# A change to a kernel

A Trainium2 kernel in Tile for eight cores. Each change is traced through the code before it is run; then its result is given, and at the end why.

## The inputs

From the reference program:

~~~python
kernel_name = 'mk_flamingo_gated_d1_seqx_r8_65349a'
~~~

The reference program's inputs, by name, type and shape, before any split over the cores:

~~~text
x: bfloat16 [32, 128, 128]
ctx_1024: bfloat16 [32, 128, 128]
mask_BxS2_ff0: bfloat16 [32, 128]
g_xattn: bfloat16 [1]
g_ffn: bfloat16 [1]
L0_xattn_wq: bfloat16 [128, 128]
L0_xattn_bq: bfloat16 [128]
L0_xattn_wk: bfloat16 [128, 128]
L0_xattn_bk: bfloat16 [128]
L0_xattn_wv: bfloat16 [128, 128]
L0_xattn_bv: bfloat16 [128]
L0_xattn_wo: bfloat16 [128, 128]
L0_xattn_bo: bfloat16 [128]
L0_ffn_gate_w: bfloat16 [128, 8]
L0_ffn_w1: bfloat16 [8, 128, 512]
L0_ffn_w3: bfloat16 [8, 128, 512]
L0_ffn_w2: bfloat16 [8, 512, 128]
~~~

## The kernel

This version passes the check below.

~~~python
from contextlib import ExitStack
import numpy as np
import ml_dtypes
import concourse.bass as bass
from concourse import mybir
from concourse.libnrt import PhysicalAddress, get_dma_mask_from_physical, logical_to_physical_core_id
AX = ("core_a", "core_b", "hbm")
BF = mybir.dt.bfloat16
F32 = mybir.dt.float32
U32 = mybir.dt.uint32
ALU = mybir.AluOpType
ACT = mybir.ActivationFunctionType
NB, S, D, H, DK, E, F = 4, 128, 128, 16, 8, 8, 512
NC = F // 128
def input_shard_spec():
    return {"x": (AX, None, None), "ctx_1024": (AX, None, None), "mask_BxS2_ff0": (AX, None)}
def send_mask(src, dst):
    full = get_dma_mask_from_physical(src, dst)
    engines = [i for i in range(16) if full >> i & 1]
    if len(engines) > 8:
        engines = engines[::2]
    return sum(1 << i for i in engines)
def constants():
    i = np.arange(128)
    window = (np.abs(i[:, None] - i[None, :]) <= 32) | (i[:, None] < 16) | (i[None, :] < 16)
    neg = np.where(window, 0.0, -1e30)
    cb = np.concatenate([np.eye(128), neg, window], 1).astype(ml_dtypes.bfloat16)
    hm = ((i[:, None] // 8) % 4 == np.arange(4)[None, :]).astype(np.float32)
    io = np.tile(np.arange(8, dtype=np.float32), (128, 1))
    hb = (i[:, None] // 8 == np.arange(16)[None, :]).astype(np.float32)
    nf = (i[:, None] > 0).astype(np.float32)
    cf = np.concatenate([np.eye(128, dtype=np.float32), hm, io, hb, nf], 1).astype(np.float32)
    return cb, cf
class Plan:
    TABLE = 1.3
    def __init__(self, slots, hop=0.19):
        self.ops, self.slots, self.hop, self.log, self.done = [], slots, hop, [], set()
    def op(self, key, eng, us, deps, fn, acq=(), rel=(), lead=0.0, tab=None):
        self.ops.append((key, eng, us, tuple(deps), fn, tuple(acq), tuple(rel), lead, tab))
    def run(self, start):
        end, free, table = dict(start), {}, "E"
        pools = {t: [0.0] * n for t, n in self.slots.items()}
        users, need, ready = {}, {}, []
        for i, o in enumerate(self.ops):
            need[i] = sum(d not in end for d in o[3])
            for d in o[3]:
                users.setdefault(d, []).append(i)
            if not need[i]:
                ready.append(i)
        data = {i: max([end[d] + self.hop for d in self.ops[i][3]] + [0.0]) for i in ready}
        while ready:
            best = None
            for i in ready:
                key, eng, us, deps, fn, acq, rel, lead, tab = self.ops[i]
                t0 = max(free.get(eng, 0.0), data[i])
                if eng == "X":
                    t0 = data[i]
                if acq:
                    if len(pools[acq[0]]) < len(acq):
                        continue
                    t0 = max(t0, sorted(pools[acq[0]])[len(acq) - 1] + self.hop)
                rank = t0 - lead + (self.TABLE if tab and tab != table else 0.0)
                if best is None or (rank, i) < best[:2]:
                    best = (rank, i, t0)
            _, i, t0 = best
            ready.remove(i)
            key, eng, us, deps, fn, acq, rel, lead, tab = self.ops[i]
            if tab and tab != table:
                table, us = tab, us + self.TABLE
            for t in acq:
                pools[t].remove(min(pools[t]))
            if eng == "X":
                for e in "AV":
                    free[e] = max(free.get(e, 0.0), t0) + us
                end[key] = max(free["A"], free["V"])
            else:
                end[key] = free[eng] = t0 + us
            for t in rel:
                pools[t].append(end[key])
            for j in users.get(key, ()):
                need[j] -= 1
                if not need[j]:
                    ready.append(j)
                    data[j] = max(end[d] + self.hop for d in self.ops[j][3])
            self.log.append((t0, us, eng, key))
            fn()
            self.done.add(key)
        return end
def kernel(tc, ins, outs):
    nc = tc.nc
    out = outs[0]
    ov = out.rearrange("(r b) t d -> b t r d", b=NB)
    cb_np, cf_np = constants()
    cb_d, cf_d = nc.inline_tensor(cb_np, name="const_bf"), nc.inline_tensor(cf_np, name="const_f32")
    V, A, P, T, SP = nc.vector, nc.scalar, nc.gpsimd, nc.tensor, nc.sync
    with (
        tc.sbuf_pool(name="const", bufs=1) as cst,
        tc.sbuf_pool(name="work", bufs=16) as wk,
        tc.sbuf_pool(name="safe", bufs=1) as sf,
        tc.psum_pool(name="big", bufs=5) as pbig,
        tc.psum_pool(name="misc", bufs=3) as pmisc,
    ):
        def sb(shape, dt, name):
            return cst.tile(shape, dt, name=name)
        X = [sb([128, 2, D], BF, f"X{h}") for h in range(2)]
        C = sb([128, NB, D], BF, "C")
        IDB, MW, CF = sb([128, 128], BF, "IDB"), sb([128, 256], BF, "MW"), sb([128, 157], F32, "CF")
        NEG, WIN = MW[:, 0:128], MW[:, 128:256]
        WQ, WK, WV, WO = (sb([128, 128], BF, n) for n in ("WQ", "WK", "WV", "WO"))
        GW, MK = sb([128, 8], BF, "GW"), sb([128, NB], BF, "MK")
        BQ, BK, BV = (sb([128, 1], BF, n) for n in ("BQ", "BK", "BV"))
        BO, GG = sb([1, 128], BF, "BO"), sb([128, 2], BF, "GG")
        W1, W3 = sb([128, E, F], BF, "W1"), sb([128, E, F], BF, "W3")
        W2 = sb([128, E, NC, D], BF, "W2")
        BIG = sb([128, 1], F32, "BIG")
        HALF, ONES, warm = sb([128, 2], F32, "HALF"), sb([1, 128], BF, "ONES"), sb([128, 2], F32, "warm")
        V.memset(HALF[:], -0.5)
        V.memset(ONES[:], 1.0)
        V.memset(BIG[:], 1e9)
        V.memset(warm[:], 1.0)
        xv = ins["x"].rearrange("b t d -> t b d")
        SP.dma_start(out=X[0][:], in_=xv[:, 0:2])
        A.dma_start(out=C[:], in_=ins["ctx_1024"].rearrange("b t d -> t b d"))
        P.dma_start(out=BK[:], in_=ins["L0_xattn_bk"][:].unsqueeze(1))
        SP.dma_start(out=IDB[:], in_=cb_d[:, 0:128])
        A.dma_start(out=WK[:], in_=ins["L0_xattn_wk"][:])
        SP.dma_start(out=X[1][:], in_=xv[:, 2:4])
        P.dma_start(out=BQ[:], in_=ins["L0_xattn_bq"][:].unsqueeze(1))
        SP.dma_start(out=WQ[:], in_=ins["L0_xattn_wq"][:])
        SP.dma_start(out=MW[:], in_=cb_d[:, 128:384])
        P.dma_start(out=GG[:, 0:1], in_=ins["g_xattn"][:].unsqueeze(0).broadcast_to([128, 1]))
        P.dma_start(out=GG[:, 1:2], in_=ins["g_ffn"][:].unsqueeze(0).broadcast_to([128, 1]))
        P.tensor_tensor(warm[:], warm[:], HALF[:], ALU.pow)
        SP.dma_start(out=CF[:], in_=cf_d[:])
        SP.dma_start(out=WV[:], in_=ins["L0_xattn_wv"][:])
        SP.dma_start(out=MK[:], in_=ins["mask_BxS2_ff0"].rearrange("b s -> s b"))
        SP.dma_start(out=BV[:], in_=ins["L0_xattn_bv"][:].unsqueeze(1))
        SP.dma_start(out=WO[:], in_=ins["L0_xattn_wo"][:])
        SP.dma_start(out=BO[:], in_=ins["L0_xattn_bo"][:].unsqueeze(0))
        SP.dma_start(out=GW[:], in_=ins["L0_ffn_gate_w"][:])
        for lo in range(0, E, 2):
            es = slice(lo, lo + 2)
            SP.dma_start(out=W1[:, es], in_=ins["L0_ffn_w1"][es].rearrange("e d f -> d e f"))
            SP.dma_start(out=W3[:, es], in_=ins["L0_ffn_w3"][es].rearrange("e d f -> d e f"))
            SP.dma_start(out=W2[:, es], in_=ins["L0_ffn_w2"][es].rearrange("e (p c) d -> p e c d", c=NC))
        IDF, HM, IOT, HB, NF = CF[:, 0:128], CF[:, 128:132], CF[:, 132:140], CF[:, 140:156], CF[:, 156:157]
        G = [sb([128, 8, D], BF, f"G{b}") for b in range(NB)]
        A.activation(warm[:], HALF[:], ACT.Exp)
        for b in range(NB):
            V.memset(G[b][:], 0.0)
        CT, XT = sb([128, NB, 128], BF, "CT"), sb([128, NB, 128], BF, "XT")
        KT, QT = sb([128, NB, 128], BF, "KT"), sb([128, NB, 128], BF, "QT")
        QX, VX = sb([128, NB, 4, 128], BF, "QX"), sb([128, NB, H, DK + 1], BF, "VX")
        XN, VR = sb([128, NB, D], BF, "XN"), sb([128, NB, 128], BF, "VR")
        st, mv, rs = sb([128, NB, 6], F32, "st"), sb([128, NB, 2], F32, "mv"), sb([128, NB], F32, "rs")
        TG, EM, TGH = sb([128, 2], F32, "TG"), sb([128, NB], F32, "EM"), sb([128, 1], F32, "TGH")
        X1, BVB = sb([128, NB, D], F32, "XRES"), sb([128, 128], BF, "BVB")
        BR, WOF, GWF = sb([128, 128], F32, "BR"), sb([128, 128], F32, "WOF"), sb([128, 8], F32, "GWF")
        BQF = sb([128, 1], F32, "BQF")
        RD = sb([128, NB, H], F32, "RD")
        ACC, ACC2 = sb([128, NB, D], F32, "ACC"), sb([128, NB, D], F32, "ACC2")
        NT, GWT = sb([128, NB, 128], BF, "NT"), sb([128, NB, E], F32, "GWT")
        PT = [sb([128, 4, 4, 128], BF, f"PT{b}") for b in range(NB)]
        R = sb([128, NB, D], BF, "R")
        OA = [sb([128, H, DK], F32, f"OA{b}") for b in range(NB)]
        kmax, qmax, bound = sb([128, 1], F32, "kmax"), sb([128, 2], F32, "qmax"), sb([128, 1], F32, "bound")
        mok, mba, mbb = (sb([128, NB], F32, n) for n in ("mok", "mba", "mbb"))
        fits, fit = sb([1, 20], F32, "fits"), sb([1, 1], mybir.dt.int32, "fit")
        SCALE, SAFE = float(1.0 / np.sqrt(DK)), 75.0
        t = {}
        plan = Plan({"b": 5, "m": 3})
        op = plan.op
        def rstd(dst, var):
            P.tensor_scalar(dst, var, 1e-5, None, ALU.add)
            P.tensor_tensor(dst, dst, HALF[:, 0:dst.shape[1]], ALU.pow)
        def psum(key, pool, tag, shape, dt=F32):
            t[key] = pool.tile(shape, dt, name=key.rstrip("0123456789_"), tag=tag)
            return t[key]
        def bn(h):
            for b in (2 * h, 2 * h + 1):
                V.bn_stats(st[:, b], X[h][:, b - 2 * h])
            for b in (2 * h, 2 * h + 1):
                V.bn_aggr(mv[:, b], st[:, b])
        def xn(h):
            for b in (2 * h, 2 * h + 1):
                V.tensor_scalar(XN[:, b], X[h][:, b - 2 * h], mv[:, b, 0:1], rs[:, b:b + 1], ALU.subtract, ALU.mult)
        def xt(h):
            p = psum(f"xt{h}", pmisc, "m", [128, 2, 128], BF)
            for b in (2 * h, 2 * h + 1):
                T.transpose(p[:, b - 2 * h], XN[:, b], IDB[:])
        def qx(h):
            hb = slice(2 * h, 2 * h + 2)
            for v in range(4):
                V.tensor_scalar(QX[:, hb, v], QT[:, hb], HM[:, v:v + 1], None, ALU.mult)
        def qbias(h, hb):
            if h == 0:
                A.activation(QT[:, hb], t["q0"][:], ACT.Identity, bias=BQ[:])
            else:
                V.tensor_scalar(QT[:, hb], t["q1"][:], BQF[:], None, ALU.add)
        def ct():
            p = psum("ct", pmisc, "m", [128, NB, 128], BF)
            for b in range(NB):
                T.transpose(p[:, b], C[:, b], IDB[:])
        def vmm():
            p = psum("v", pbig, "b", [128, NB, 128])
            for b in range(NB):
                T.matmul(p[:, b], CT[:, b], WV[:], start=True, stop=True)
        def vx():
            V.tensor_tensor(VX[:, :, :, 0:DK], t["v"][:].rearrange("p b (h k) -> p b h k", h=H),
                            EM[:].unsqueeze(2).unsqueeze(3).broadcast_to([128, NB, H, DK]), ALU.mult)
        def brow():
            p = psum("br", pmisc, "m", [128, 128])
            T.matmul(p[:], BVB[:], WO[:], start=True, stop=False)
            T.matmul(p[:], ONES[:], BO[:], start=False, stop=True)
        op("BQF", "P", 0.12, ["bq"], lambda: P.tensor_copy(BQF[:], BQ[:]))
        op("bn0", "V", 0.62, ["x0"], lambda: bn(0), lead=0.5)
        op("rs0", "P", 0.95, ["bn0"], lambda: rstd(rs[:, 0:2], mv[:, 0:2, 1]))
        op("ct", "T", 0.43, ["c"], ct, ["m"], lead=0.3)
        op("CT", "V", 0.35, ["ct"], lambda: V.tensor_copy(CT[:], t["ct"][:]), (), ["m"], lead=0.2)
        op("k", "T", 0.45, ["CT", "wk"], lambda: T.matmul(psum("k", pbig, "b", [128, NB, 128])[:], WK[:], CT[:], start=True, stop=True), ["b"], lead=0.3)
        op("KT", "A", 0.57, ["k", "bk"], lambda: A.activation(KT[:], t["k"][:], ACT.Identity, bias=BK[:]), (), ["b"], lead=0.3)
        op("bn1", "V", 0.62, ["x1"], lambda: bn(1))
        op("xn0", "V", 0.45, ["rs0"], lambda: xn(0), lead=0.4)
        op("rs1", "P", 0.95, ["bn1"], lambda: rstd(rs[:, 2:4], mv[:, 2:4, 1]))
        for h in range(2):
            hb = slice(2 * h, 2 * h + 2)
            if h == 1:
                op("xn1", "V", 0.45, ["rs1"], lambda: xn(1), lead=0.3)
            op(f"xt{h}", "T", 0.25, [f"xn{h}"], lambda h=h: xt(h), ["m"], lead=0.4)
            op(f"XT{h}", "V", 0.2, [f"xt{h}"], lambda h=h, hb=hb: V.tensor_copy(XT[:, hb], t[f"xt{h}"][:]), (), ["m"], lead=0.4)
            op(f"q{h}", "T", 0.25, [f"XT{h}", "wq"], lambda h=h, hb=hb: T.matmul(psum(f"q{h}", pbig, "b", [128, 2, 128])[:], WQ[:], XT[:, hb], start=True, stop=True), ["b"], lead=0.4)
            op(f"QT{h}", "AV"[h], 0.36, [f"q{h}", "BQF" if h else "bq"], lambda h=h, hb=hb: qbias(h, hb), (), ["b"], lead=0.3)
            op(f"qx{h}", "V", 0.8, [f"QT{h}", "cf"], lambda h=h: qx(h), lead=0.4)
        X_ = mybir.AxisListType.X
        def mask_bad():
            P.tensor_scalar(mba[:], MK[:], -20.0, None, ALU.is_ge)
            P.tensor_scalar(mbb[:], MK[:], 9.0, None, ALU.is_le)
            P.tensor_tensor(mba[:], mba[:], mbb[:], ALU.mult)
            P.tensor_scalar(mbb[:], MK[:], -1000.0, NF, ALU.is_le, ALU.mult)
            P.tensor_tensor(mba[:], mba[:], mbb[:], ALU.add)
            P.tensor_scalar(mok[:], mba[:], -1.0, 1.0, ALU.mult, ALU.add)
        def bounds():
            p = psum("row", pmisc, "m", [1, 20])
            T.matmul(p[:, 0:16], bound[:], HB, start=True, stop=True)
            T.matmul(p[:, 16:20], BIG[:], mok[:], start=True, stop=True)
        op("mbad", "P", 1.2, ["mk", "cf"], mask_bad)
        op("kmax", "V", 0.6, ["KT"], lambda: V.reduce_max(kmax[:], KT[:].rearrange("p b t -> p (b t)"), X_, apply_absolute_value=True))
        for h in range(2):
            op(f"qmax{h}", "V", 0.34, [f"QT{h}"], lambda h=h: V.reduce_max(
                qmax[:, h:h + 1], QT[:, 2 * h:2 * h + 2].rearrange("p b t -> p (b t)"), X_, apply_absolute_value=True))
        op("bound", "V", 0.2, ["kmax", "qmax0", "qmax1"], lambda: V.scalar_tensor_tensor(
            bound[:], qmax[:, 0:1], qmax[:, 1:2], kmax[:], ALU.max, ALU.mult), lead=0.4)
        op("row", "T", 0.2, ["bound", "mbad"], bounds, ["m"], lead=0.4)
        op("fits", "V", 0.08, ["row"], lambda: V.tensor_scalar(fits[:], t["row"][:], SAFE / SCALE, None, ALU.is_le), (), ["m"], lead=0.4)
        op("fit", "V", 0.08, ["fits"], lambda: V.tensor_reduce(fit[:], fits[:], X_, ALU.min), lead=0.4)
        def safe_attention():
            def stile(name, shape, dt=F32):
                return sf.tile(shape, dt, name=name)
            kd, qd, vd = (tc.dram_tile([NB, 128, 128], BF, name=n) for n in ("safe_k", "safe_q", "safe_v"))
            A.dma_start(out=kd.rearrange("b c s -> c b s"), in_=KT[:])
            A.dma_start(out=qd.rearrange("b c s -> c b s"), in_=QT[:])
            A.dma_start(out=vd.rearrange("b s c -> s b c"), in_=VR[:])
            for b in range(NB):
                mk, qn = stile("s_mk", [128, 128], BF), stile("s_qn", [128, 128], BF)
                A.dma_start(out=mk[:], in_=ins["mask_BxS2_ff0"][b:b + 1].broadcast_to([128, 128]))
                A.dma_start(out=qn[:], in_=qd[b].rearrange("c s -> s c"))
                qs, add = stile("s_q", [128, H, DK]), stile("s_add", [128, 128])
                V.tensor_scalar(qs[:].rearrange("p h k -> p (h k)"), qn[:], SCALE, None, ALU.mult)
                V.scalar_tensor_tensor(add[:], NEG, 3.3e8, mk[:], ALU.mult, ALU.add)
                for u in range(2):
                    hs, cs = slice(8 * u, 8 * u + 8), slice(64 * u, 64 * u + 64)
                    kb = stile("s_kv", [128, 64, 128], BF)
                    A.dma_start(out=kb[:], in_=kd[b, cs].unsqueeze(0).broadcast_to([128, 64, 128]))
                    pr, s, o = stile("s_pr", [128, 8192]), stile("s_s", [128, 8, 128]), stile("s_o", [128, 8, DK])
                    mx, dn = stile("s_mx", [128, 8]), stile("s_dn", [128, 8])
                    ps = pr[:].rearrange("p (h s k) -> p h s k", h=8, s=128)
                    pv = pr[:].rearrange("p (h k s) -> p h k s", h=8, s=128)
                    V.tensor_tensor(ps, kb[:].rearrange("p (h k) s -> p h s k", h=8),
                                    qs[:, hs].unsqueeze(2).broadcast_to([128, 8, 128, DK]), ALU.mult)
                    V.tensor_reduce(s[:], ps, X_, ALU.add)
                    V.tensor_tensor(s[:], s[:], add[:].unsqueeze(1).broadcast_to([128, 8, 128]), ALU.add)
                    V.reduce_max(mx[:], s[:], X_)
                    V.tensor_tensor(s[:], s[:], mx[:].unsqueeze(2).broadcast_to([128, 8, 128]), ALU.subtract)
                    A.activation(s[:], s[:], ACT.Exp)
                    V.tensor_reduce(dn[:], s[:], X_, ALU.add)
                    V.reciprocal(dn[:], dn[:])
                    vb = stile("s_kv", [128, 128, 64], BF)
                    A.dma_start(out=vb[:], in_=vd[b, :, cs].unsqueeze(0).broadcast_to([128, 128, 64]))
                    V.tensor_tensor(pv, vb[:].rearrange("p s (h k) -> p h k s", h=8),
                                    s[:].unsqueeze(2).broadcast_to([128, 8, DK, 128]), ALU.mult)
                    V.tensor_reduce(o[:], pv, X_, ALU.add)
                    dst = OA[b][:, hs] if f"O{b}" in plan.done else VX[:, b, hs, 0:DK]
                    V.tensor_tensor(dst, o[:], dn[:].unsqueeze(2).broadcast_to([128, 8, DK]), ALU.mult)
        def guard():
            ok = nc.values_load(fit[0:1, 0:1], engines=(mybir.EngineType.Activation, mybir.EngineType.DVE, mybir.EngineType.SP))
            with tc.If(ok == 0, preferred_fallthrough_block=False):
                safe_attention()
                V.tensor_scalar(NEG, IDF, 1e30, -1e30, ALU.mult, ALU.add)
                V.memset(QX[:], 0.0)
                V.memset(VX[:, :, :, DK], 1.0)
                for b in range(NB):
                    for g in range(4):
                        if f"O{b}" in plan.done:
                            continue
                        if f"exp{b}{g}" in plan.done:
                            V.tensor_copy(PT[b][:, g], IDB[:].unsqueeze(1).broadcast_to([128, 4, 128]))
                        elif f"mask{b}{g}" in plan.done:
                            V.tensor_copy(t[f"s{b}_{g}"][:], NEG.unsqueeze(1).broadcast_to([128, 4, 128]))
        op("guard", "X", 0.4, ["fit", "O0", "VR", "VX", "VX1", "qx1"], guard)
        def smask(b, g):
            T.matmul(psum(f"s{b}_{g}", pbig, "b", [128, 4, 128])[:], IDB[:], NEG.unsqueeze(1).broadcast_to([128, 4, 128]), start=True, stop=False)
        def scores(b, gs):
            for g in gs:
                rows = slice(32 * g, 32 * g + 32)
                T.matmul(t[f"s{b}_{g}"][:], KT[rows, b], QX[rows, b], start=False, stop=True)
        def attn_ops(b):
            for h in range(2):
                gs = (2 * h, 2 * h + 1)
                for g in gs:
                    op(f"mask{b}{g}", "T", 0.43 if b == 0 else 0.25, ["neg"], lambda g=g: smask(b, g), ["b"])
                op(f"s{'ab'[h]}{b}", "T", 0.5 if b == 0 else 0.35, [f"mask{b}{g}" for g in gs] + [f"qx{b // 2}", "KT"],
                   lambda gs=gs: scores(b, gs), lead=0.5)
            for g in range(4):
                op(f"exp{b}{g}", "A", 0.48, [f"s{'aabb'[g]}{b}"], lambda g=g: A.activation(PT[b][:, g], t[f"s{b}_{g}"][:], ACT.Exp, scale=SCALE), (), ["b"], 0.2, "E")
        def attend_ops(b):
            w = {}
            def pv():
                fp = psum(f"fp{b}", pmisc, "m", [128, 512])
                w["o"] = fp[:, 0:144].rearrange("p (h k) -> p h k", h=H)
                w["ot"], w["w"], w["n"], w["l"] = fp[:, 144:272], fp[:, 272:400], fp[:, 0:128], fp[:, 400:408]
                for h in range(H):
                    T.matmul(w["o"][:, h], PT[b][:, h // 4, h % 4], VX[:, b, h], start=True, stop=True)
            def tile(n, shape, dt=F32):
                w[n] = wk.tile(shape, dt, name=n)
                return w[n][:]
            k = f"exp{b}3"
            def seq(name, eng, us, fn, extra=(), acq=(), rel=()):
                nonlocal k
                op(f"{name}{b}", eng, us, [k, *extra], fn, acq, rel, lead=0.3 - 0.03 * b)
                k = f"{name}{b}"
            seq("pv", "T", 0.42, pv, (["guard"] if b else []) + ["VX", "VX1", f"exp{b}0", f"exp{b}1", f"exp{b}2"], ["m"])
            seq("rd", "V", 0.17, lambda: V.reciprocal(RD[:, b], w["o"][:, :, DK]))
            seq("O", "V", 0.2, lambda: V.tensor_tensor(OA[b][:], w["o"][:, :, 0:DK], RD[:, b].unsqueeze(2).broadcast_to([128, H, DK]), ALU.mult))
            seq("ot", "T", 0.13, lambda: T.transpose(w["ot"], OA[b][:].rearrange("p h k -> p (h k)"), IDF), ["guard"])
            seq("OT", "V", 0.2, lambda: V.tensor_copy(tile("OT", [128, 128]), w["ot"]))
            seq("wo", "T", 0.26, lambda: T.matmul(w["w"], w["OT"][:], WOF[:], start=True, stop=True), ["WOF"])
            seq("x2", "V", 0.27, lambda: V.scalar_tensor_tensor(ACC[:, b], w["w"], TG[:, 0:1], X1[:, b], ALU.mult, ALU.add), ["X1"])
            seq("st", "V", 0.2, lambda: V.bn_stats(tile("st2", [128, 6]), ACC[:, b]))
            seq("mv", "V", 0.08, lambda: V.bn_aggr(tile("mv2", [128, 2]), w["st2"][:]))
            seq("r2", "P", 0.8, lambda: rstd(tile("rs2", [128, 1]), w["mv2"][:, 1:2]))
            seq("N2", "V", 0.26, lambda: V.tensor_scalar(tile("N2", [128, 128]), ACC[:, b], w["mv2"][:, 0:1], w["rs2"][:], ALU.subtract, ALU.mult))
            seq("n", "T", 0.13, lambda: T.transpose(w["n"], w["N2"][:], IDF))
            seq("NT", "V", 0.2, lambda: V.tensor_copy(NT[:, b], w["n"]))
            seq("NTF", "A", 0.17, lambda: A.copy(tile("NTF", [128, 128]), w["n"]))
            seq("l", "T", 0.15, lambda: T.matmul(w["l"], w["NTF"][:], GWF[:], start=True, stop=True), ["WOF"])
            seq("lg", "V", 0.08, lambda: V.tensor_copy(tile("lg", [128, 8]), w["l"]), (), (), ["m"])
            seq("top", "V", 0.08, lambda: V.max(tile("top", [128, 8]), w["lg"][:]))
            op(f"dl{b}", "P", 0.15, [k], lambda: P.tensor_tensor(tile("dl", [128, 1]), w["top"][:, 0:1], w["top"][:, 1:2], ALU.subtract))
            seq("idx", "V", 0.08, lambda: V.max_index(tile("idx", [128, 8], U32), w["top"][:], w["lg"][:]))
            seq("idf", "P", 0.13, lambda: P.tensor_copy(tile("idf", [128, 2]), w["idx"][:, 0:2]))
            op(f"th{b}", "A", 0.1, [f"dl{b}"], lambda: A.activation(tile("th", [128, 1]), w["dl"][:], ACT.Tanh, scale=0.5))
            def weights():
                ww = tile("ww", [128, 2])
                P.tensor_scalar(ww[:, 0:1], w["th"][:], 1.0, TGH[:], ALU.add, ALU.mult)
                P.tensor_tensor(ww[:, 1:2], TG[:, 1:2], ww[:, 0:1], ALU.subtract)
                P.tensor_scalar(tile("g0", [128, 8]), IOT, w["idf"][:, 0:1], ww[:, 0:1], ALU.is_equal, ALU.mult)
                P.tensor_scalar(tile("g1", [128, 8]), IOT, w["idf"][:, 1:2], ww[:, 1:2], ALU.is_equal, ALU.mult)
                P.tensor_tensor(GWT[:, b], w["g0"][:], w["g1"][:], ALU.add)
            seq("gw", "P", 1.35, weights, [f"th{b}", "TGH"])
        attn_ops(0)
        op("EM", "A", 0.1, ["mk"], lambda: A.activation(EM[:], MK[:], ACT.Exp), tab="E")
        op("TG", "A", 0.1, ["gg"], lambda: A.activation(TG[:], GG[:], ACT.Tanh))
        op("v", "T", 0.3, ["CT", "wv"], vmm, ["b"])
        op("VR", "A", 0.57, ["v"], lambda: A.copy(VR[:], t["v"][:]))
        op("VX", "V", 0.61, ["VR", "EM"], vx, (), ["b"])
        op("VX1", "P", 0.3, ["EM"], lambda: P.tensor_copy(VX[:, :, :, DK], EM[:].unsqueeze(2).broadcast_to([128, NB, H])))
        attn_ops(1)
        op("BVB", "P", 0.23, ["wo"], lambda: P.tensor_copy(BVB[:], BV[:].broadcast_to([128, 128])))
        op("WOF", "P", 0.4, ["wo", "gw"], lambda: (P.tensor_copy(WOF[:], WO[:]), P.tensor_copy(GWF[:], GW[:])))
        op("TGH", "P", 0.2, ["TG"], lambda: P.tensor_scalar(TGH[:], TG[:, 1:2], 0.5, None, ALU.mult))
        op("br", "T", 0.25, ["BVB"], brow, ["m"])
        op("BR", "V", 0.26, ["br", "TG"], lambda: V.tensor_scalar(BR[:], t["br"][:], TG[:, 0:1], None, ALU.mult), (), ["m"])
        op("X1", "P", 1.3, ["BR"], lambda: [P.tensor_tensor(X1[:, 2 * h:2 * h + 2], X[h][:], BR[:].unsqueeze(1).broadcast_to([128, 2, 128]), ALU.add) for h in range(2)])
        attend_ops(0)
        attn_ops(2)
        attend_ops(1)
        attn_ops(3)
        attend_ops(2)
        attend_ops(3)
        def expert_ops(b, e):
            w = {}
            w1v = W1[:, e].rearrange("d (p c) -> d c p", c=NC)
            w3v = W3[:, e].rearrange("d (p c) -> d c p", c=NC)
            def hmm(name, wv):
                w[name] = pbig.tile([128, NC, 128], F32, name=name, tag="b")
                for c in range(NC):
                    T.matmul(w[name][:, c], wv[:, c], NT[:, b], start=True, stop=True)
            def silu():
                w["sl"] = wk.tile([128, NC, 128], BF, name="sl")
                A.activation(w["sl"][:], w["h1"][:], ACT.Silu)
            def hh():
                w["hh"] = wk.tile([128, NC, 128], BF, name="hh")
                V.tensor_tensor(w["hh"][:], w["h3"][:], w["sl"][:], ALU.mult)
            def ymm():
                w["y"] = pmisc.tile([128, 128], F32, name="y", tag="m")
                for c in range(NC):
                    T.matmul(w["y"][:], w["hh"][:, c], W2[:, e, c], start=(c == 0), stop=(c == NC - 1))
            n = f"{b}{e}"
            op(f"h1{n}", "T", 0.27, [f"NT{b}", f"w1{e // 2}"], lambda: hmm("h1", w1v), ["b"], lead=0.0)
            op(f"h3{n}", "T", 0.27, [f"h1{n}", f"w3{e // 2}"], lambda: hmm("h3", w3v), ["b"], lead=0.0)
            op(f"sl{n}", "A", 0.48, [f"h1{n}"], silu, (), ["b"], 0.0, "S")
            op(f"hh{n}", "V", 0.6, [f"h3{n}", f"sl{n}"], hh, (), ["b"])
            op(f"y{n}", "T", 0.27, [f"hh{n}", f"w2{e // 2}"], ymm, ["m"])
            gw = GWT[:, b, e:e + 1]
            if e in (0, 2):
                op(f"z{n}", "V", 0.26, [f"y{n}", f"gw{b}"], lambda: V.scalar_tensor_tensor(ACC[:, b], w["y"][:], gw, ACC[:, b], ALU.mult, ALU.add), (), ["m"])
            elif e == 7:
                op(f"z{n}", "V", 0.26, [f"y{n}", f"S{b}"], lambda: V.scalar_tensor_tensor(R[:, b], w["y"][:], gw, ACC[:, b], ALU.mult, ALU.add), (), ["m"])
            else:
                def scaled():
                    w["ya"] = wk.tile([128, 128], F32, name="ya") if e > 1 else None
                    A.activation(w["ya"][:] if e > 1 else ACC2[:, b], w["y"][:], ACT.Copy, scale=gw)
                op(f"z{n}", "A", 0.25, [f"y{n}", f"gw{b}"], scaled, (), ["m"])
                if e > 1:
                    op(f"a{n}", "P", 0.41, [f"z{n}", f"z{b}1"], lambda: P.tensor_tensor(ACC2[:, b], ACC2[:, b], w["ya"][:], ALU.add))
            if e == 6:
                op(f"S{b}", "P", 0.41, [f"a{b}3", f"a{b}4", f"a{b}5", f"a{n}", f"z{b}0", f"z{b}2"], lambda: P.tensor_tensor(ACC[:, b], ACC[:, b], ACC2[:, b], ALU.add))
        with ExitStack() as stack:
            cc = None
            def open_collective():
                nonlocal cc
                cc = stack.enter_context(tc.collective(replica_groups=[list(range(8))], shared_outs=[g[:] for g in G], sems=NB))
            def send(b):
                for arm in tc.SwitchCoreId([mybir.EngineType.Pool]):
                    rank = arm.logical % 8
                    if rank == 0:
                        cc.wait_entry_barrier(synchronizes=[G[b][:]])
                        cc.wait_inc(cc.sems[b], 7 * 8, acquire=[G[b][:]])
                    else:
                        root = logical_to_physical_core_id(arm.logical - rank, arm.node_id_4, trn_type="TRN2")
                        pa = PhysicalAddress.from_phys(root, node_id=arm.node_id_4)
                        cc.remote_dma(G[b][:, rank, :], R[:, b], remote_sem=cc.sems[b], pid=pa.pnc,
                                      routing_id=pa.rid, dma_engine_mask=send_mask(arm.pa.phys, root))
                SP.dma_start(out=ov[b][:, 0], in_=R[:, b])
                SP.dma_start(out=ov[b][:, 1:8], in_=G[b][:, 1:8])
            for b in range(NB):
                for e in range(E):
                    expert_ops(b, e)
                op(f"send{b}", "P", 1.0, [f"z{b}7", "coll"], lambda b=b: send(b))
            op("coll", "P", 0.6, ["X1"], open_collective)
            eng = mybir.EngineType
            stack.enter_context(tc.manual_schedule(engines={eng.PE, eng.Activation, eng.DVE, eng.Pool}))
            arrive = {"x0": 2.43, "c": 3.37, "x1": 3.9, "wk": 3.6, "bk": 3.6, "wq": 4.2, "neg": 4.5, "bq": 4.3, "cf": 4.9,
                      "wv": 5.2, "mk": 5.7, "wo": 6.4, "gg": 5.7, "gw": 7.1}
            for i in range(12):
                arrive[("w1", "w3", "w2")[i % 3] + str(i // 3)] = 8.0 + 0.78 * i
            plan.run(arrive)
~~~

## The check

Each version is built for the chip and then run in the instruction-level simulator with its race detector on. The run must end, and the outputs must be finite and agree with the reference within bounds. A version can fail by a data race, a semaphore race, a deadlock, NaN or inf, wrong values, a read of memory that it has not written, or a refusal by the build. The simulator fills memory that was never written with NaN and refuses most reads of bytes that still belong to an earlier tile. Tile gives a tile its slot at its first write; tiles of one tag take their slots in the order in which the code first writes them, while other ready work may be reordered; a deadlock over slots is found when the kernel is built.

## Change 1, to the kernel above

~~~diff
--- before.py
+++ after.py
@@ -144,10 +144,8 @@
             SP.dma_start(out=W3[:, es], in_=ins["L0_ffn_w3"][es].rearrange("e d f -> d e f"))
             SP.dma_start(out=W2[:, es], in_=ins["L0_ffn_w2"][es].rearrange("e (p c) d -> p e c d", c=NC))
         IDF, HM, IOT, HB, NF = CF[:, 0:128], CF[:, 128:132], CF[:, 132:140], CF[:, 140:156], CF[:, 156:157]
-        G = [sb([128, 8, D], BF, f"G{b}") for b in range(NB)]
+        G = [tc.dram_tile([7, 128, D], BF, name=f"G{b}") for b in range(NB)]
         A.activation(warm[:], HALF[:], ACT.Exp)
-        for b in range(NB):
-            V.memset(G[b][:], 0.0)
         CT, XT = sb([128, NB, 128], BF, "CT"), sb([128, NB, 128], BF, "XT")
         KT, QT = sb([128, NB, 128], BF, "KT"), sb([128, NB, 128], BF, "QT")
         QX, VX = sb([128, NB, 4, 128], BF, "QX"), sb([128, NB, H, DK + 1], BF, "VX")
@@ -429,20 +427,20 @@
             cc = None
             def open_collective():
                 nonlocal cc
-                cc = stack.enter_context(tc.collective(replica_groups=[list(range(8))], shared_outs=[g[:] for g in G], sems=NB))
+                cc = stack.enter_context(tc.collective(replica_groups=[list(range(8))], shared_outs=G, sems=NB))
             def send(b):
                 for arm in tc.SwitchCoreId([mybir.EngineType.Pool]):
                     rank = arm.logical % 8
                     if rank == 0:
-                        cc.wait_entry_barrier(synchronizes=[G[b][:]])
-                        cc.wait_inc(cc.sems[b], 7 * 8, acquire=[G[b][:]])
+                        cc.wait_entry_barrier(synchronizes=[G[b]])
+                        cc.wait_inc(cc.sems[b], 7 * 8, acquire=[G[b]])
                     else:
                         root = logical_to_physical_core_id(arm.logical - rank, arm.node_id_4, trn_type="TRN2")
                         pa = PhysicalAddress.from_phys(root, node_id=arm.node_id_4)
-                        cc.remote_dma(G[b][:, rank, :], R[:, b], remote_sem=cc.sems[b], pid=pa.pnc,
+                        cc.remote_dma(G[b][rank - 1], R[:, b], remote_sem=cc.sems[b], pid=pa.pnc,
                                       routing_id=pa.rid, dma_engine_mask=send_mask(arm.pa.phys, root))
                 SP.dma_start(out=ov[b][:, 0], in_=R[:, b])
-                SP.dma_start(out=ov[b][:, 1:8], in_=G[b][:, 1:8])
+                SP.dma_start(out=out.rearrange("(r b) t d -> b r t d", b=NB)[b, 1:8], in_=G[b])
             for b in range(NB):
                 for e in range(E):
                     expert_ops(b, e)
~~~

### Trace

1. The diff, hunk by hunk.
 - Hunk 1a: `G` changes from four SBUF tiles `[128, 8, D]` BF16 to four DRAM tiles `[7, 128, D]` through `tc.dram_tile`.
 - Hunk 1b: the loop `V.memset(G[b][:], 0.0)`, four DVE instructions, is removed.
 - Hunk 2a: `shared_outs=[g[:] for g in G]` becomes `shared_outs=G`; `sems=NB` is unchanged.
 - Hunk 2b: on rank 0, `synchronizes` and `acquire` name `G[b]`; the count stays `7 * 8`.
 - Hunk 2c: on ranks 1 to 7 the destination becomes `G[b][rank - 1]`.
 - Hunk 2d: the closing SP copy becomes DRAM to DRAM, `out...[b, 1:8]` from `G[b]`.

2. Type of the new `G[b]`. Does a DRAM tile stand without `[:]`? The kernel's own `kd, qd, vd = (tc.dram_tile(...))` are used as `kd.rearrange(...)`, `out=kd.rearrange(...)` and `kd[b, cs]`, so the object slices and rearranges as an access pattern. `shared_outs=G` and `acquire=[G[b]]` therefore receive the same kind of object as the earlier `g[:]`.

3. Shapes of the remote write. The source `R[:, b]` is `[128, 128]` BF16, 256 bytes per partition. The destination `G[b][rank - 1]` is `[128, 128]`, with index 0 for rank 1, 3 for rank 4 and 6 for rank 7. The first dimension is 7, so every index is in bounds, and the seven senders name disjoint 32 KiB blocks. No two senders write one byte.

4. Shapes of the final copy. `out.rearrange("(r b) t d -> b r t d", b=NB)[b, 1:8]` is `[7, 128, 128]`; `G[b]` is `[7, 128, 128]`. Element `[r-1, t, d]` goes to core r's batch b, row t. In the old form `ov` is `b t r d`, and `ov[b][:, 1:8]` paired with `G[b][:, 1:8]` gave the same map. The row order is kept. Own data goes through `ov[b][:, 0]`, at r = 0, so the two stores to `out` do not overlap.

5. Semaphore values. Each of seven senders delivers to `cc.sems[b]` of the root; the wait is for 56, or 8 per sender. `send_mask` thins the engine list when it exceeds 8, and neither it nor the wait changed. Could a DRAM destination alter the count per sender? The mask is computed from `arm.pa.phys` and `root`, not from the destination's memory, so 56 stands as far as the printed lines show. The four batches have four semaphores, so batch 1 cannot satisfy batch 0's wait.

6. Order on the root. Is the copy from `G[b]` held until the data lands? `cc.wait_inc(cc.sems[b], 7 * 8, acquire=[G[b]])` acquires the whole tile, and the SP copy reads that tile after it in program order, so Tile has a dependency from the acquire to the read. The semaphore counts landed data: the Trainium skill, on DMA, states that the increment is a strongly ordered write that lands after that engine's earlier data. The root's copy therefore reads seven written blocks.

7. Waits that leave with the memsets. On the root, the memset was a local write that the remote writes had to follow, which is what the entry barrier covered. With no local write there is no such hazard left. On DVE, the neighbours are the constant memsets and `bn(0)`, and none reads `G`. SBUF falls by 4 × 2 KiB per partition, so space is not at issue.

8. Legality of a DRAM-to-DRAM copy on SP. The outermost dimension is 7 on both sides, so per the Trainium skill's rule it spreads over 7 engines, and the sequencer posts the remaining increments. Each engine moves one 32 KiB block, nowhere near 65,535 descriptors. Whether `cc.remote_dma` accepts a DRAM destination is not printed; the skill's hang notes do speak of remote DMAs into HBM, so the memory itself is no obstacle.

9. Who writes `G[b]` on ranks 1 to 7? The two SP copies stand after the `for arm` loop, at the indentation of `send`, outside every arm. Every core therefore runs `SP.dma_start(out=...[b, 1:8], in_=G[b])`. The arm for rank r ≠ 0 holds only `cc.remote_dma`, whose `pid=pa.pnc` and `routing_id=pa.rid` come from `root = logical_to_physical_core_id(arm.logical - rank, ...)`. Its bytes land in core 0's `G`, never in the sender's own copy.

10. First trip on core 3, b = 0. Rank is 3; it sends `R[:, 0]` to core 0's `G[0][2]`. Its own `G[0]` has no memset, no incoming remote write (every sender addresses core 0) and no other writer. SP then copies 7 × 128 × 128 elements from it into `out`. Trip b = 2 does the same with `G[2]`, and b = 3 with `G[3]`. The same holds on all seven non-root cores.

11. Did anything fill those bytes before? In the earlier version `V.memset(G[b][:], 0.0)` ran on every core, so non-root cores stored zeros for blocks 1 to 7. That was the only local write, and it is gone. Could the `acquire` serve as a write on core 3? It can satisfy Tile's tracing, since all arms are traced, so the build need not object. At run time only rank 0 takes that arm, and no bytes are written elsewhere.

12. Consequence. The simulator fills never-written memory with NaN, and the copy on core 3 reads unwritten bytes. Whether non-root outputs are compared by value is not printed. The fault is the read itself, which happens before any comparison of outputs.

13. Weighing. Indices, shapes, counts and the root's ordering close. The open fault is the unconditional read of `G[b]` on ranks 1 to 7, certain on every schedule because no writer exists there. It should be met at the first `send0` copy on a non-root core, as a read of never-written memory, with NaN as the second label for the same event. Some chance of passing remains if those cores' outputs and DRAM reads go unchecked.

Verdict before the run: it reads memory that it has not written, or goes out of bounds (chance of passing: 23 in 100).

### Result

The version produced NaN or inf.

~~~text
concourse.bass_interp.WorkerFailure: Worker process crashed during simulation: 2 (exit code 1), 5 (exit code 1)
Worker 2 raised bass_rust.NonfiniteError: G0_170 has 114688 nan elements, 100%
(The other workers' errors are in this exception's `raised`, and on stderr.)
~~~

## Trying a fix

Steps 10 to 12 found it: `G0_170` is the local `G[0]` on workers 2 and 5, both non-root, and 114688 is 7 × 128 × 128, the whole unfilled tile. A local zero fill must precede the collective for all four batches, as the removed memsets did.

~~~diff
--- before.py
+++ after.py
@@ -147,4 +147,8 @@
         G = [tc.dram_tile([7, 128, D], BF, name=f"G{b}") for b in range(NB)]
         A.activation(warm[:], HALF[:], ACT.Exp)
+        Z = sb([128, 7, D], BF, "Z")
+        V.memset(Z[:], 0.0)
+        for b in range(NB):
+            SP.dma_start(out=G[b].rearrange("r t d -> t r d"), in_=Z[:])
         CT, XT = sb([128, NB, 128], BF, "CT"), sb([128, NB, 128], BF, "XT")
         KT, QT = sb([128, NB, 128], BF, "KT"), sb([128, NB, 128], BF, "QT")
~~~

Every core now writes all 114688 elements of each `G[b]` before `open_collective`, so non-root copies read zeros as before the change. `Z` takes 1792 bytes per partition, less than the four old SBUF tiles. The new risk is on the root, where the entry barrier must order a DMA fill, not a memset, before the remote writes. A DRAM destination with the count of 56 is also unproved, because only non-root workers failed. The old pattern favours a pass. Chance of passing: 77 in 100.

The patched version passed the check.

The run confirms that filling `G` on every core removes the NaN, and that a DRAM destination works with the count of 56; it was not run on a chip. "`G0_170` is the local `G[0]` on workers 2 and 5" goes too far: the printed error is worker 2's alone. The patch cures the undefined read and keeps `G` in DRAM. It gives up the removal of the fill: four DMAs whose bytes the root's senders overwrite.

## Why change 1 failed

The deciding rule is the checker's NaN fill, stated with the check and confirmed by the message. A `cc.wait_inc` with `acquire` only makes later accesses wait for a count; it writes no bytes, so it could not stand in for `V.memset(G[b][:], 0.0)`, which ran on all cores and protected this read before the change. On a chip the seven other cores would copy old HBM bytes into their own `out` blocks while the root's result stays whole (not run). Those blocks held zeros before the change, and whether they are compared by value is not printed; the NaN fill exposes the read without that comparison.

The trace in hindsight. Steps 9 to 11 decided it, finding the copy outside every arm and no writer of `G` on ranks 1 to 7.

Step 13 is off in its label: "as a read of never-written memory, with NaN as the second label". The check stopped on `NonfiniteError` and classed the result as NaN or inf. Its chance of passing "if those cores' outputs and DRAM reads go unchecked" is closed: the DRAM tile itself was reported.

Step 8's doubt "Whether `cc.remote_dma` accepts a DRAM destination is not printed" is settled by the patched version, which keeps that destination. Step 7's "With no local write there is no such hazard left" held for the failing version; the patched version has a local fill again, which on the root the remote writes have to follow. No second fault showed.

To carry over. When a gather buffer's zero fill is removed or its memory changes, list for each rank, not only the root, who writes the buffer before any copy that stands outside the rank arms.
